# Ordering of GpSimd instructions around the preparation of the second batch's key and value buffers in the attention phase

A Trainium2 kernel in raw Bass, reviewed for correctness before it was run.

## The reference

~~~python
import numpy as np
import jax
import jax.numpy as jnp
def _softmax(x, axis=-1):
    return jax.nn.softmax(x, axis=axis)
def _gelu(x):
    return jax.nn.gelu(x, approximate=True)
def _silu(x):
    return jax.nn.silu(x)
def _sigmoid(x):
    return jax.nn.sigmoid(x)
def _layernorm(x, axis=-1, eps=1e-05):
    m = jnp.mean(x, axis=axis, keepdims=True)
    v = jnp.var(x, axis=axis, keepdims=True)
    return (x - m) / jnp.sqrt(v + eps)
def _scatter_add(tgt, idx, src, axis=0):
    return tgt.at[idx].add(src)
def _segment_sum(src, seg, n):
    return jax.ops.segment_sum(src, seg, n)
kernel_name = 'mk_seq_preln_d1_jaxref_r4_7a8758'
def setup_inputs(seed: int=0):
    np.random.seed(seed)
    _w = jnp.asarray
    def _L0_attn_setup():
        import jax, jax.numpy as jnp
        import numpy as np
        B, L, D = (2, 512, 256)
        H, HD = (16, 64)
        LD = 64
        key = jax.random.key(seed)
        ks = jax.random.split(key, 6)
        s = lambda fan_in: 1.0 / np.sqrt(fan_in)
        x_bld = jax.random.normal(ks[0], (B, L, D), dtype=jnp.float32)
        Wq = jax.random.normal(ks[1], (D, H, HD), dtype=jnp.float32) * s(D)
        Wkv_down = jax.random.normal(ks[2], (D, LD), dtype=jnp.float32) * s(D)
        Wk_up = jax.random.normal(ks[3], (LD, H, HD), dtype=jnp.float32) * s(LD)
        Wv_up = jax.random.normal(ks[4], (LD, H, HD), dtype=jnp.float32) * s(LD)
        Wout = jax.random.normal(ks[5], (H, HD, D), dtype=jnp.float32) * s(H * HD)
        return {'x_bld': x_bld, 'Wq': Wq, 'Wkv_down': Wkv_down, 'Wk_up': Wk_up, 'Wv_up': Wv_up, 'Wout': Wout}
    _L0_attn_in = _L0_attn_setup()
    def _L0_ffn_setup():
        import jax, jax.numpy as jnp
        import numpy as np
        H, I, E, NS, C = (256, 256, 6, 2, 2)
        TOPK = 2
        TEMP = 1.0
        EPS = 1e-06
        key = jax.random.key(seed)
        ks = jax.random.split(key, 20)
        sd = 0.02
        inp = {'x': jax.random.normal(ks[0], (4, 512, H), jnp.float32), 'router_W': jax.random.normal(ks[1], (C, H, E), jnp.float32) * sd, 'router_b': jax.random.normal(ks[2], (C, E), jnp.float32) * sd, 'gate_bias': jax.random.normal(ks[3], (C, E), jnp.float32) * sd, 'exp_Wup': jax.random.normal(ks[4], (E, H, I), jnp.float32) * sd, 'exp_bup': jnp.zeros((E, I), jnp.float32), 'exp_Wg': jax.random.normal(ks[5], (E, I, I), jnp.float32) * sd, 'exp_bg': jnp.zeros((E, I), jnp.float32), 'exp_Wdown': jax.random.normal(ks[6], (E, I, H), jnp.float32) * sd, 'exp_bdown': jnp.zeros((E, H), jnp.float32), 'share_Wup': jax.random.normal(ks[7], (H, NS * I), jnp.float32) * sd, 'share_bup': jnp.zeros((NS * I,), jnp.float32), 'share_Wg': jax.random.normal(ks[8], (I, I), jnp.float32) * sd, 'share_bg': jnp.zeros((I,), jnp.float32), 'share_Wdown': jax.random.normal(ks[9], (I, H), jnp.float32) * sd, 'share_bdown': jnp.zeros((H,), jnp.float32), 'norm_w': jnp.ones((C, H), jnp.float32)}
        return inp
    _L0_ffn_in = _L0_ffn_setup()
    _d = {'L0_attn_x_bld': _L0_attn_in['x_bld'], 'L0_attn_Wq': _L0_attn_in['Wq'], 'L0_attn_Wkv_down': _L0_attn_in['Wkv_down'], 'L0_attn_Wk_up': _L0_attn_in['Wk_up'], 'L0_attn_Wv_up': _L0_attn_in['Wv_up'], 'L0_attn_Wout': _L0_attn_in['Wout'], 'L0_ffn_router_W': _L0_ffn_in['router_W'], 'L0_ffn_router_b': _L0_ffn_in['router_b'], 'L0_ffn_gate_bias': _L0_ffn_in['gate_bias'], 'L0_ffn_exp_Wup': _L0_ffn_in['exp_Wup'], 'L0_ffn_exp_bup': _L0_ffn_in['exp_bup'], 'L0_ffn_exp_Wg': _L0_ffn_in['exp_Wg'], 'L0_ffn_exp_bg': _L0_ffn_in['exp_bg'], 'L0_ffn_exp_Wdown': _L0_ffn_in['exp_Wdown'], 'L0_ffn_exp_bdown': _L0_ffn_in['exp_bdown'], 'L0_ffn_share_Wup': _L0_ffn_in['share_Wup'], 'L0_ffn_share_bup': _L0_ffn_in['share_bup'], 'L0_ffn_share_Wg': _L0_ffn_in['share_Wg'], 'L0_ffn_share_bg': _L0_ffn_in['share_bg'], 'L0_ffn_share_Wdown': _L0_ffn_in['share_Wdown'], 'L0_ffn_share_bdown': _L0_ffn_in['share_bdown'], 'L0_ffn_norm_w': _L0_ffn_in['norm_w']}
    _x0 = _d['L0_attn_x_bld']
    _d['L0_attn_x_bld'] = jax.random.normal(jax.random.fold_in(jax.random.key(seed), 1), (2, 2048, 256), dtype=_x0.dtype)
    del _x0
    return _d
def reference(L0_attn_x_bld, L0_attn_Wq, L0_attn_Wkv_down, L0_attn_Wk_up, L0_attn_Wv_up, L0_attn_Wout, L0_ffn_router_W, L0_ffn_router_b, L0_ffn_gate_bias, L0_ffn_exp_Wup, L0_ffn_exp_bup, L0_ffn_exp_Wg, L0_ffn_exp_bg, L0_ffn_exp_Wdown, L0_ffn_exp_bdown, L0_ffn_share_Wup, L0_ffn_share_bup, L0_ffn_share_Wg, L0_ffn_share_bg, L0_ffn_share_Wdown, L0_ffn_share_bdown, L0_ffn_norm_w):
    def _L0_attn_ref(x_bld, Wq, Wkv_down, Wk_up, Wv_up, Wout):
        import jax, jax.numpy as jnp
        import numpy as np
        B, L, D = (2, 512, 256)
        H, HD = (16, 64)
        LD = 64
        q_blhd = jnp.einsum('bld,dhk->blhk', x_bld, Wq)
        latent_bll = jnp.einsum('bld,dc->blc', x_bld, Wkv_down)
        k_blhd = jnp.einsum('blc,chk->blhk', latent_bll, Wk_up)
        v_blhd = jnp.einsum('blc,chk->blhk', latent_bll, Wv_up)
        attn = jnp.einsum('bqhd,bkhd->bhqk', q_blhd, k_blhd) / jnp.sqrt(jnp.asarray(HD, dtype=x_bld.dtype))
        l = x_bld.shape[1]
        mask = (jnp.arange(l)[None, :] <= jnp.arange(l)[:, None])[None, None]
        neg_inf = jnp.finfo(attn.dtype).min
        attn = jax.nn.softmax(jnp.where(mask, attn, neg_inf), axis=-1)
        y_blhd = jnp.einsum('bhqk,bkhd->bqhd', attn, v_blhd)
        return jnp.einsum('bqhd,hdo->bqo', y_blhd, Wout)
    def _L0_ffn_ref(x, router_W, router_b, gate_bias, exp_Wup, exp_bup, exp_Wg, exp_bg, exp_Wdown, exp_bdown, share_Wup, share_bup, share_Wg, share_bg, share_Wdown, share_bdown, norm_w):
        import jax, jax.numpy as jnp
        import numpy as np
        H, I, E, NS, C = (256, 256, 6, 2, 2)
        TOPK = 2
        TEMP = 1.0
        EPS = 1e-06
        B, S, Hd = x.shape
        xf = x.reshape(-1, Hd)
        for j in range(C):
            residual = xf
            gate = (xf @ router_W[j] + router_b[j]) / TEMP
            biased = gate + gate_bias[j]
            _, ids = jax.lax.top_k(biased, TOPK)
            sel = (ids[:, :, None] == jnp.arange(E)[None, None, :]).any(axis=1)
            weights = jax.nn.softmax(jnp.where(sel, gate, -jnp.inf), axis=-1)
            h = jnp.einsum('nh,ehi->eni', xf, exp_Wup) + exp_bup[:, None, :]
            h = jax.nn.silu(jnp.einsum('eni,eij->enj', h, exp_Wg) + exp_bg[:, None, :]) * h
            eo = jnp.einsum('eni,eih->enh', h, exp_Wdown) + exp_bdown[:, None, :]
            combined = jnp.einsum('ne,enh->nh', weights, eo)
            s = (xf @ share_Wup + share_bup).reshape(-1, NS, I)
            s = jax.nn.silu(s @ share_Wg + share_bg) * s
            share_out = (s @ share_Wdown + share_bdown).sum(axis=1)
            z = combined + share_out
            y = residual + z
            y = y * jax.lax.rsqrt(jnp.mean(y * y, axis=-1, keepdims=True) + EPS) * norm_w[j]
            xf = y
        return xf.reshape(B, S, Hd)
    x = L0_attn_x_bld
    x = x + _L0_attn_ref(_layernorm(x, axis=-1), L0_attn_Wq, L0_attn_Wkv_down, L0_attn_Wk_up, L0_attn_Wv_up, L0_attn_Wout)
    x = x + _L0_ffn_ref(_layernorm(x, axis=-1), L0_ffn_router_W, L0_ffn_router_b, L0_ffn_gate_bias, L0_ffn_exp_Wup, L0_ffn_exp_bup, L0_ffn_exp_Wg, L0_ffn_exp_bg, L0_ffn_exp_Wdown, L0_ffn_exp_bdown, L0_ffn_share_Wup, L0_ffn_share_bup, L0_ffn_share_Wg, L0_ffn_share_bg, L0_ffn_share_Wdown, L0_ffn_share_bdown, L0_ffn_norm_w)
    return x
_drawn_inputs = setup_inputs
def setup_inputs(seed=0):
    import zlib
    import numpy as np
    out = dict(_drawn_inputs(seed))
    spreads = {'L0_ffn_exp_bup': (0.0, 0.8),
     'L0_ffn_exp_bg': (0.0, 0.8),
     'L0_ffn_exp_bdown': (0.0, 0.1),
     'L0_ffn_share_bup': (0.0, 0.8),
     'L0_ffn_share_bg': (0.0, 0.8),
     'L0_ffn_share_bdown': (0.0, 0.1),
     'L0_ffn_norm_w': (1.0, 0.2)}
    factors = {'L0_ffn_router_b': 6.295,
     'L0_ffn_gate_bias': 5.317,
     'L0_ffn_exp_Wup': 8.0,
     'L0_ffn_exp_Wg': 8.0,
     'L0_ffn_exp_Wdown': 8.0,
     'L0_ffn_share_Wup': 5.291,
     'L0_ffn_share_Wg': 6.877,
     'L0_ffn_share_Wdown': 5.138}
    for name, (base, spread) in spreads.items():
        noise = np.random.default_rng([zlib.crc32(name.encode()), seed]).standard_normal(out[name].shape)
        drawn = base * np.exp(spread * noise) if base else spread * noise
        out[name] = jnp.asarray(drawn.astype(out[name].dtype))
    for name, factor in factors.items():
        out[name] = (out[name] * factor).astype(out[name].dtype)
    return out
~~~

## The kernel before

This version failed with a data race:

~~~text
RaceCondition: Serialization hazard (Pool instruction with Q7 core 4 writing SBUF partitions 64-79 then Pool instruction with Q7 core 0 writing SBUF partitions 64-79): the earlier instruction is Pool instruction #529 and engine Pool is only synchronized with Pool instructions through #525 when the current instruction issues; two Q7 cores both reading, or both writing, the same 16 SBUF partitions at the same time can corrupt data and hang the Pool engine (seen on trn2 hardware). Make the Pool engine wait for the earlier instruction's completion before it issues the current one.
Earlier instruction:
I-25754 :  PL TensorTensor wait:S[a_latent_used]>=473 out=[dt.float32r@pl_set:[[4096, 128], [1, 512]]] in=[dt.float32@pr_set:[[4096, 128], [1, 512]], dt.float32@ph_set:[[4096, 128], [1, 512]]] op=AluOpType.subtract  update:S[a_lo_pool]++1
Current instruction:
I-25757 :  PL Memset wait:S[a_kept]>=512 out=[dt.float32@k_lo1_set+131072:[[2048, 1], [1, 2048]]] mode=Const constant=3212836864  update:S[a_filled]++1
~~~

Parts that the change does not touch are left out, as marked.

~~~python
from contextlib import ExitStack
import numpy as np
import concourse.bass as bass
from concourse import mybir
F32 = mybir.dt.float32
F32R = mybir.dt.float32r
ALU = mybir.AluOpType
ACT = mybir.ActivationFunctionType
AX = mybir.AxisListType
P = 128
B, L, D = 2, 2048, 256
H, HD, LD = 16, 64, 64
E, I = 6, 256
NE = 8
ROUNDS = 2
DT = D // P
BLK = 512
TPB = BLK // P
QB = L // BLK
KT = L // P
PAIRS = H // 2
NBLK = B * QB
SCALE = float(HD) ** -0.5
MASK = -1.0e30
LN_EPS, RMS_EPS = 1e-5, 1e-6
DMA = 16
SCORE_STEPS = [(qb, kt) for qb in range(QB) for kt in range(TPB * (qb + 1))]
MAX_STEPS = [(TPB * qb + j, c) for qb in range(QB) for j in range(TPB) for c in range(qb + 1)]
STEPS = len(SCORE_STEPS)
INVERT_AFTER = 8
DIVIDE_AFTER = 13
LAG = 5
RING = 8
PR_RING = 4
# ... lines 35 to 44 left out
def build_weights(nc, T, w, zero_rows):
    with ExitStack() as ctx:
        def sb(name, shape, dt=F32):
            return ctx.enter_context(nc.sbuf_tensor(name, shape, dt))
        names = ["qk_loaded", "vo_loaded", "d_loaded", "zeroed", "made", "m_ready", "n_ready", "hi_done", "lo_done",
                 "zero_set", "zero_stored"]
        S = {n: ctx.enter_context(nc.semaphore("w_" + n)) for n in names}
# ... lines 52 to 136 left out
TURNS = B * PAIRS
BANK_JOBS = [(1, "row", 0, 3), (5, "row", 1, 0), (8, "proj", 2, 0), (13, "row", 1, 1), (16, "proj", 2, 1),
             (25, "row", 1, 2), (28, "proj", 2, 2), (34, "proj", 2, 3), (41, "row", 1, 3),
             (45, "row", 2, 0), (53, "row", 2, 1), (65, "row", 2, 2)]
TOKEN_JOBS = [(20, "turn", 0, 0), (37, "turn", 0, 1), (49, "turn", 1, 0), (57, "turn", 1, 1),
              (61, "turn", 2, 0), (69, "turn", 2, 1), (73, "turn", 3, 0), (77, "turn", 3, 1)]
LATENT_JOBS = [(20, "lat", 0, 0), (37, "lat", 1, 0), (49, "lat", 2, 0), (57, "lat", 3, 0),
               (61, "value", 0, 0), (69, "value", 1, 0), (73, "value", 2, 0), (77, "value", 3, 0)]
MOMENTS_AT = {6: 0, 24: 1, 52: 2, 64: 3}
RSTD_AT = {8: 0, 26: 1, 54: 2, 66: 3}
NORM_AT = {14: 0, 32: 1, 58: 2, 70: 3}
SPLITS = [(6, 1, 3), (9, 2, 0), (17, 2, 1), (29, 2, 2), (44, 2, 3), (47, 3, 0), (54, 3, 1), (66, 3, 2)]
FIRST_ROWS = 3
FIRST_SPLITS = 7
FIRST_JOBS = QB + FIRST_ROWS
# ... lines 152 to 158 left out
JOBS = [turn_jobs(p) for p in range(TURNS)]
JOBS_BEFORE = [FIRST_JOBS + sum(len(j) for j in JOBS[:p]) for p in range(TURNS)]
ON_DVE = [s % STEPS in (10, 20, 30) for s in range(2 * STEPS)]
DVE_LOS, POOL_LOS = sum(ON_DVE), 2 * STEPS - sum(ON_DVE)
def los_before(s, on_dve):
    return sum(1 for t in range(s) if ON_DVE[t] == on_dve)
def same_bank_before(s):
# ... lines 166 to 171 left out
DIAGONALS = diagonals_before(2 * STEPS)
def block_end(qb):
    return 2 * (qb + 1) * (qb + 2) - 1
def build_attention(nc, T, x_in, y_dram, recip_rows, zero_rows, x_slots, m_kept, n_kept):
    with ExitStack() as ctx:
        def sb(name, shape, dt=F32):
            return ctx.enter_context(nc.sbuf_tensor(name, shape, dt))
        names = ["loaded0", "loaded1", "loaded2", "loaded3",
# ... lines 180 to 199 left out
                 "probs_hi",
                 "lo_dve", "lo_pool",
                 "latent_used",
                 "y_copied",
# ... lines 204 to 211 left out
        S = {n: ctx.enter_context(nc.semaphore("a_" + n)) for n in names}
# ... lines 213 to 237 left out
        SCORE_BANK, MAX_BANK, Y_BANK, BANK = 0, 3, 5, 7
        TURN_BANKS = [(0, 1), (2, 5)]
        LAT_BANK = 6
        START_JOBS = [("proj", 0), ("proj", 1), ("row", 0), ("proj", 2), ("row", 1), ("proj", 3), ("row", 2)]
# ... lines 242 to 260 left out
        NSPLITS = len(SPLITS)
# ... lines 262 to 281 left out
        def wait_lo(eng, p, s):
            if s < 0:
                p, s = p - 1, s + 2 * STEPS
            if ON_DVE[s]:
                eng.wait_ge(S["lo_dve"], DVE_LOS * p + los_before(s + 1, True))
            else:
                eng.wait_ge(S["lo_pool"], POOL_LOS * p + los_before(s + 1, False))
        def make_lo(eng, p, s, first, sem):
            qb, kt = SCORE_STEPS[s % STEPS]
# ... lines 291 to 296 left out
        with nc.Block() as block:
            @block.sync
            def _(sp):
# ... lines 300 to 338 left out
                def clear_slots(n):
                    rows = x_slots[n // 16].rearrange("r d -> (r d)").rearrange("(a p n) -> a p n", p=P, n=ZERO)
                    sp.dma_start(rows[n % 16], zero_rows).then_inc(S["cleared"], DMA)
                def turn(p, more, first=False):
                    for half in range(2):
                        for qb in range(QB):
# ... lines 345 to 381 left out
            def _(pe):
# ... lines 383 to 391 left out
                def row(qb, head, job):
# ... lines 393 to 397 left out
                    pe.transpose(ps[0:TPB, BANK, 0:P], mx[:, qb % 2, :], T["ident"][:, :]).then_inc(S["bank_made"], 1)
                def max_scores(half, m, split_no, n, seq, first=False):
                    i, c = MAX_STEPS[m]
                    if c == 0 and i % TPB == 0:
# ... lines 402 to 409 left out
                def scores(half, m, s, p, first, last):
# ... lines 411 to 419 left out
                    k = slice(kt * P, (kt + 1) * P)
                    pe.matmul(out, khs[p // PAIRS][:, k], qa[half][:, q], start=True, stop=False)
                    pe.matmul(out, kls[p // PAIRS][0:LD + 1, k], qc[half][:, q], start=False, stop=True).then_inc(S["scored"], 1)
                def use_latents(p, s):
                    half, m = s // STEPS, s % STEPS
# ... lines 425 to 427 left out
                    if ON_DVE[s]:
                        pe.wait_ge(S["lo_dve"], DVE_LOS * p + los_before(s + 1, True))
                    else:
                        pe.wait_ge(S["lo_pool"], POOL_LOS * p + los_before(s + 1, False))
                    if kt == 0:
                        n = 4 * half + qb
# ... lines 434 to 438 left out
                    v_hi, v_lo = vas[p // PAIRS], vcs[p // PAIRS]
                    pe.matmul(out, v_hi[:, kt, :], ph[:, b, 0:w], start=kt == 0, stop=False)
                    pe.matmul(out, v_lo[:, kt, :], ph[:, b, 0:w], start=False, stop=False)
                    pe.matmul(out, v_hi[:, kt, :], pl[:, b, 0:w], start=False,
                              stop=kt == TPB * (qb + 1) - 1).then_inc(S["latent_used"], 1)
                def turn_next(g, dt, job):
# ... lines 445 to 502 left out
                        pe.wait_ge(S["v_lo"], g)
                    terms = [(a, m, dt) for a, m in (("wd_hi", xh), ("wd_hi", xl), ("wd_lo", xh)) for dt in range(DT)]
                    for n, (a, m, dt) in enumerate(terms):
                        mm = pe.matmul(ps[:, LAT_BANK, :], T[a][:, dt, :], m[:, dt, c],
                                       start=n == 0, stop=n == len(terms) - 1)
                    mm.then_inc(S["lat"], 1)
                def turn_latents(g):
                    pe.wait_ge(S["lat_copied"], g + 1)
                    for j in range(TPB):
                        t = TPB * g + j
                        mm = pe.transpose(ps[:, LAT_BANK, j * LD:(j + 1) * LD], lat[:, t * P:(t + 1) * P],
                                          T["ident"][0:LD, 0:LD])
                    mm.then_inc(S["lat_turned"], 1)
                def start_project(g):
                    pe.wait_ge(S["x_lo"], DT * (g + 1))
                    project(0, g, project_job(g))
                turn_x(0)
                turn_x(1)
                start_project(0)
                latents(0)
                turn_latents(0)
                for g in range(QB):
                    if g:
                        row(g - 1, 0, first_row_job(g - 1))
                    early, late = first_max_steps(g)
                    for n, m in enumerate(early + late):
                        max_scores(0, m, g, m, 0, first=m < 2)
                        if n == 0 and g + 1 < QB:
                            start_project(g + 1)
                        if n == 1 and g + 1 < QB:
                            latents(g + 1)
                        if n == 2 and g + 2 < QB:
                            turn_x(g + 2)
                        if n == 3 and g + 1 < QB:
                            turn_latents(g + 1)
                pe.wait_ge(S["v_lo"], QB)
                pe.wait_ge(S["k_lo"], QB)
                pe.wait_ge(S["filled"], 3)
                turns(pe, turn)
                for s in range(2 * STEPS - LAG, 2 * STEPS):
                    use_latents(TURNS - 1, s)
            @block.scalar
            def _(act):
                def read_queries(pair, qb, job, first=False):
                    act.wait_ge(S["bank_made"], job + 1)
                    if not first:
                        act.wait_ge(S["q_hi"], 8 * (pair - 1) + 4 + qb + 1)
                        act.wait_ge(S["q_lo"], 8 * (pair - 1) + 4 + qb + 1)
                        act.wait_ge(S["q_copy"], 8 * (pair - 1) + 4 + qb + 1)
                    act.activation(q_raw[:, BLK * qb:BLK * (qb + 1)], ps[:, BANK, :], ACT.Copy).then_inc(S["bank_read"], 1)
                def read_row(head, half, qb, job):
                    act.wait_ge(S["bank_made"], job + 1)
                    if not isinstance(head, int) or head >= 1:
                        act.wait_ge(S[f"row_in{qb}"], DMA * head)
                    act.activation(max_rows[:, qb, :], ps[0:TPB, BANK, 0:P], ACT.Copy).then_inc(S["bank_read"], 1)
                    act.wait_ge(S["bank_read"], job + 1)
                    act.dma_start(f32(qc[half][LD:LD + 1, BLK * qb:BLK * (qb + 1)]),
                                  f32(max_rows[:, qb, :])).then_inc(S[f"row_in{qb}"], DMA)
                def copy_queries(half, qb, read, scored):
                    if read is not None:
                        act.wait_ge(S["bank_read"], read)
                    if scored is not None:
                        act.wait_ge(S["scored"], scored)
                    c = slice(BLK * qb, BLK * (qb + 1))
                    act.activation(qc[half][0:LD, c], q_raw[half * LD:(half + 1) * LD, c], ACT.Copy).then_inc(S["q_copy"], 1)
                def x_hi_next(g, dt, job):
                    act.wait_ge(S["bank_made"], job + 1)
                    act.activation(xh[:, dt, BLK * g:BLK * (g + 1)], ps[:, BANK, :], ACT.Copy).then_inc(S["x_hi"], 1)
                def latents_hi_next(g, job):
                    c = slice(BLK * g, BLK * (g + 1))
                    act.wait_ge(S["bank_made"], job + 1)
                    if g == 0:
                        act.wait_ge(S["staged"], 2 * DMA * PAIRS)
                        act.wait_ge(S["kept"], DMA * KEPT)
                    act.activation(khs[1][:, c], ps[:, BANK, :], ACT.Copy).then_inc(S["k_hi"], 1)
                    act.activation(lat_next[:, c], ps[0:LD, BANK, :], ACT.Copy).then_inc(S["lat_copied"], 1)
                def values_hi_next(g, job):
                    act.wait_ge(S["bank_made"], job + 1)
                    if g == 0:
                        act.wait_ge(S["filled"], 6)
                    act.activation(vas[1][:, TPB * g:TPB * (g + 1), 0:LD],
                                   ps[:, BANK, 0:TPB * LD].rearrange("p (t c) -> p t c", c=LD), ACT.Copy).then_inc(S["v_hi"], 1)
                def copy_sums(p, half, qb):
                    act.wait_ge(S["latent_used"], 2 * STEPS * p + STEPS * half + block_end(qb) + 1)
                    if not isinstance(p, int) or 2 * p + half >= 1:
                        act.wait_ge(S[f"stored{qb}"], DMA * (2 * p + half))
                    act.activation(y[:, qb, :], ps[:, Y_BANK + qb % 2, :], ACT.Copy).then_inc(S["y_copied"], 1)
                def turn(p, first, last):
                    for s in range(2 * STEPS):
                        block_jobs(copy_sums, s, LAG + 1, p, first)
                        qb, kt = SCORE_STEPS[s % STEPS]
                        w = BLK - P * max(0, kt - TPB * qb)
                        if is_diagonal(s):
                            act.wait_ge(S["masked"], DIAGONALS * p + diagonals_before(s + 1))
                        else:
                            act.wait_ge(S["scored"], 2 * STEPS * p + s + 1)
                        src = ps[:, SCORE_BANK + s % 3, 0:w]
                        if not (first and s < PR_RING):
                            wait_lo(act, p, s - PR_RING)
                        act.activation(pr[:, s % PR_RING, 0:w], src, ACT.Exp).then_inc(S["probs"], 1)
                        if not (first and s < RING):
                            act.wait_ge(S["latent_used"], 2 * STEPS * p + s - RING + 1)
                        act.activation(ph[:, s % RING, 0:w], src, ACT.Exp).then_inc(S["probs_hi"], 1)
                        for job, (_, kind, head, jqb) in jobs_at(s, p):
                            if kind == "row":
                                read_row(2 * p + head, head % 2, jqb, job)
                            elif kind == "proj":
                                read_queries(p + 1, jqb, job)
                            elif kind == "turn":
                                x_hi_next(head, jqb, job)
                            elif kind == "lat":
                                latents_hi_next(head, job)
                            else:
                                values_hi_next(head, job)
                        for n, (_, head, jqb) in splits_at(s, last):
                            copy_queries(head % 2, jqb, *split_waits(p, head, jqb, first))
                def x_hi(g):
                    act.wait_ge(S["turned"], g + 1)
                    for dt in range(DT):
                        act.activation(xh[:, dt, BLK * g:BLK * (g + 1)], ps[:, TURN_BANKS[g % 2][dt], :],
                                       ACT.Copy).then_inc(S["x_hi"], 1)
                def latents_hi(g):
                    c = slice(BLK * g, BLK * (g + 1))
                    act.wait_ge(S["lat"], g + 1)
                    act.activation(kh[:, c], ps[:, LAT_BANK, :], ACT.Copy).then_inc(S["k_hi"], 1)
                    act.activation(lat[:, c], ps[0:LD, LAT_BANK, :], ACT.Copy).then_inc(S["lat_copied"], 1)
                def values_hi(g):
                    act.wait_ge(S["lat_turned"], g + 1)
                    act.activation(va[:, TPB * g:TPB * (g + 1), 0:LD],
                                   ps[:, LAT_BANK, 0:TPB * LD].rearrange("p (t c) -> p t c", c=LD),
                                   ACT.Copy).then_inc(S["v_hi"], 1)
                def start_group(g):
                    read_queries(0, g, project_job(g), first=True)
                    latents_hi(g)
                    copy_queries(0, g, project_job(g) + 1, None)
                x_hi(0)
                x_hi(1)
                start_group(0)
                values_hi(0)
                for g in range(QB):
                    if g:
                        read_row(0, 0, g - 1, first_row_job(g - 1))
                    if g + 1 < QB:
                        start_group(g + 1)
                    if g + 2 < QB:
                        x_hi(g + 2)
                    if g + 1 < QB:
                        values_hi(g + 1)
                for n in range(QB, FIRST_SPLITS):
                    copy_queries(1, n - QB, project_job(n - QB) + 1, None)
                turns(act, turn)
                late_jobs(copy_sums, LAG + 1)
            @block.gpsimd
            def _(pool):
                def split_lo(half, qb, no, los=None):
                    if los is not None:
                        pool.wait_ge(S["lo_pool"], los)
                    c = slice(BLK * qb, BLK * (qb + 1))
                    hi, lo = slice(half * LD, (half + 1) * LD), slice((1 - half) * LD, (2 - half) * LD)
                    pool.wait_ge(S["q_hi"], no + 1)
                    pool.tensor_tensor(qa[half][lo, c], q_raw[hi, c], f32(qa[half][hi, c]),
                                       ALU.subtract).then_inc(S["q_lo"], 1)
                    pool.wait_ge(S["q_lo"], no + 1)
                def turn(p, first, last):
                    for s in range(2 * STEPS):
                        if not ON_DVE[s]:
                            make_lo(pool, p, s, first, S["lo_pool"])
                        for n, (_, head, qb) in splits_at(s, last):
                            split_lo(head % 2, qb, FIRST_SPLITS + NSPLITS * p + n,
                                     POOL_LOS * p + los_before(s + 1, False))
                        if p == PAIRS - 2 and s in RSTD_AT:
                            rstd_next(RSTD_AT[s])
                        if p == PAIRS - 2 and s == 0:
                            pool.wait_ge(S["staged"], 2 * DMA * PAIRS)
                            pool.wait_ge(S["kept"], DMA * KEPT)
                            fill(1)
                def rstd_next(g):
                    pool.wait_ge(S["mean"], KT + TPB * (g + 1))
                    pool.tensor_scalar(mv_next[:, :, 1:2], mv_next[:, :, 1:2], LN_EPS, None, ALU.add).then_inc(S["var"], 1)
                    pool.wait_ge(S["var"], QB + g + 1)
                    pool.tensor_tensor(mv_next[:, :, 1:2], mv_next[:, :, 1:2], T["minus_half"][:, 0:TPB, None],
                                       ALU.pow).then_inc(S["rstd"], 1)
                def fill(seq):
                    pool.memset(f32(kls[seq][LD:LD + 1, :]), -1.0).then_inc(S["filled"], 1)
                    pool.wait_ge(S["filled"], 3 * seq + 1)
                    pool.memset(f32(vas[seq][:, :, LD:P]), 1.0).then_inc(S["filled"], 1)
                    pool.memset(f32(vcs[seq][:, :, LD:P]), 0.0).then_inc(S["filled"], 1)
                def rstd(g):
                    ts = slice(TPB * g, TPB * (g + 1))
                    pool.wait_ge(S["mean"], TPB * (g + 1))
                    pool.tensor_scalar(ve[:, ts, :], mv[:, ts, 1:2], LN_EPS, None, ALU.add).then_inc(S["var"], 1)
                    pool.wait_ge(S["var"], g + 1)
                    pool.tensor_tensor(rs[:, ts, :], ve[:, ts, :], T["minus_half"][:, 0:TPB, None],
                                       ALU.pow).then_inc(S["rstd"], 1)
                def keys_lo(g):
                    c = slice(BLK * g, BLK * (g + 1))
                    pool.wait_ge(S["lat_copied"], g + 1)
                    pool.tensor_tensor(kl[0:LD, c], lat[:, c], f32(kh[0:LD, c]), ALU.subtract).then_inc(S["k_lo"], 1)
                    pool.wait_ge(S["k_lo"], g + 1)
                fill(0)
                rstd(0)
                rstd(1)
                rstd(2)
                for g in range(QB):
                    pool.wait_ge(S["rstd"], QB if g >= 2 else QB - 1)
                    split_lo(0, g, g)
                    if g == 1:
                        rstd(QB - 1)
                    keys_lo(g)
                for n in range(QB, FIRST_SPLITS):
                    split_lo(1, n - QB, n)
                turns(pool, turn)
            @block.vector
            def _(dve):
                def split_hi(half, qb, read, scored):
                    dve.wait_ge(S["bank_read"], read)
                    if scored is not None:
                        dve.wait_ge(S["scored"], scored)
                    c = slice(BLK * qb, BLK * (qb + 1))
                    hi = slice(half * LD, (half + 1) * LD)
                    dve.tensor_copy(qa[half][hi, c], q_raw[hi, c]).then_inc(S["q_hi"], 1)
                def mask_scores(p, s):
                    src = ps[:, SCORE_BANK + s % 3, 0:P]
                    dve.wait_ge(S["scored"], 2 * STEPS * p + s + 1)
                    dve.tensor_tensor(src, src, T["mask_kq"][:, :], ALU.add).then_inc(S["masked"], 1)
                def invert(p, half, qb):
                    dve.wait_ge(S["sums_in"], DMA * (8 * p + 4 * half + qb + 1))
                    dve.reciprocal(sums[:, qb, :], sums[:, qb, :]).then_inc(S["recip"], 1)
                def divide(p, half, qb):
                    dve.wait_ge(S["recip_in"], DMA * (8 * p + 4 * half + qb + 1))
                    dve.tensor_tensor(y[0:LD, qb, :], y[0:LD, qb, :], rec[:, qb, :], ALU.mult).then_inc(S["normed"], 1)
                def turn(p, first, last):
                    for s in range(2 * STEPS):
                        half, m = s // STEPS, s % STEPS
                        if is_diagonal(s):
                            mask_scores(p, s)
                        if not (last and half == 1):
                            qb = MAX_STEPS[m][0] // TPB
                            h2, q2 = (half + 1, qb - 2) if qb >= 2 else (half, qb + 2)
                            made = rows_to(p, h2, q2)
                            read_max(m, STEPS + 2 * STEPS * p + s, 8 * p + 4 * (half + 1) + qb, made)
                        for n, (_, head, qb) in splits_at(s, last):
                            split_hi(head % 2, qb, *split_waits(p, head, qb, first))
                        if s and ON_DVE[s - 1]:
                            make_lo(dve, p, s - 1, first, S["lo_dve"])
                        block_jobs(invert, s, INVERT_AFTER, p, first)
                        block_jobs(divide, s, DIVIDE_AFTER, p, first)
                        if p == PAIRS - 2 and s in MOMENTS_AT:
                            moments_next(MOMENTS_AT[s])
                        if p == PAIRS - 2 and s in NORM_AT:
                            norm_next(NORM_AT[s])
                        for job, (_, kind, head, jqb) in jobs_at(s - 1, p) if s else jobs_at(2 * STEPS - 1, p - 1) if p else ():
                            if kind == "turn":
                                x_lo_next(head, jqb)
                            elif kind == "lat":
                                keys_lo_next(head)
                            elif kind == "value":
                                values_lo_next(head)
                def moments_next(g):
                    dve.wait_ge(S[f"loaded{g}"], 2 * DMA)
                    if g:
                        dve.wait_ge(S["x_normed"], KT + TPB * g)
                    for j in range(0, TPB, 2):
                        n = KT + TPB * g + j
                        dve.wait_ge(S["mean"], n)
                        for k in range(2):
                            dve.bn_stats(st_next[:, k, :], x_next[:, TPB * (g % 2) + j + k, :]).then_inc(S["stats"], 1)
                        for k in range(2):
                            dve.wait_ge(S["stats"], n + k + 1)
                            dve.bn_aggr(mv_next[:, j + k, :], st_next[:, k, :]).then_inc(S["mean"], 1)
                def norm_next(g):
                    dve.wait_ge(S["rstd"], QB + g + 1)
                    for j in range(TPB):
                        row = x_next[:, TPB * (g % 2) + j, :]
                        dve.tensor_scalar(row, row, mv_next[:, j, 0:1], mv_next[:, j, 1:2],
                                          ALU.subtract, ALU.mult).then_inc(S["x_normed"], 1)
                def x_lo_next(g, dt):
                    dve.wait_ge(S["x_hi"], DT * (QB + g) + dt + 1)
                    o = (slice(None), dt, slice(BLK * g, BLK * (g + 1)))
                    dve.tensor_tensor(xl[o], ps[:, BANK, :], f32(xh[o]), ALU.subtract).then_inc(S["bank_read"], 1)
                def keys_lo_next(g):
                    dve.wait_ge(S["lat_copied"], QB + g + 1)
                    c = slice(BLK * g, BLK * (g + 1))
                    dve.tensor_tensor(kls[1][0:LD, c], ps[0:LD, BANK, :], f32(khs[1][0:LD, c]), ALU.subtract).then_inc(S["bank_read"], 1)
                def values_lo_next(g):
                    dve.wait_ge(S["v_hi"], QB + g + 1)
                    o = (slice(None), slice(TPB * g, TPB * (g + 1)), slice(0, LD))
                    dve.tensor_tensor(vcs[1][o], ps[:, BANK, 0:TPB * LD].rearrange("p (t c) -> p t c", c=LD),
                                      f32(vas[1][o]), ALU.subtract).then_inc(S["bank_read"], 1)
                def read_max(m, n, block_no, made):
                    i, c = MAX_STEPS[m]
                    j, qb = i % TPB, i // TPB
                    src = ps[:, MAX_BANK + m % 2, :]
                    dst = part[:, qb % 2, j, c:c + 1] if qb else mx[:, 0, j:j + 1]
                    dve.wait_ge(S["max_scored"], n + 1)
                    if qb == 0 and j == 0 and made is not None:
                        dve.wait_ge(S["bank_made"], made)
                    w = BLK if c < qb else P * (j + 1)
                    if c == qb:
                        dve.tensor_tensor(src[:, w - P:w], src[:, w - P:w], T["mask_qk"][:, :],
                                          ALU.add).then_inc(S["max_masked"], 1)
                        dve.wait_ge(S["max_masked"], TPB * block_no + j + 1)
                    ins = dve.tensor_reduce(dst, src[:, 0:w], AX.X, ALU.max)
                    ins.then_inc(S["max_read"], 1)
                    if j == TPB - 1 and c == qb and qb:
                        dve.wait_ge(S["max_read"], n + 1)
                        if made is not None:
                            dve.wait_ge(S["bank_made"], made)
                        dve.tensor_reduce(mx[:, qb % 2, :], part[:, qb % 2, :, 0:qb + 1], AX.X,
                                          ALU.max).then_inc(S["block_max"], 1)
                def moments(g):
                    ts = range(TPB * g, TPB * (g + 1))
                    dve.wait_ge(S[f"loaded{g}"], DMA)
                    for t in ts:
                        dve.bn_stats(st[:, t, :], x[:, t, :]).then_inc(S["stats"], 1)
                    for t in ts:
                        dve.wait_ge(S["stats"], t + 1)
                        dve.bn_aggr(mv[:, t, :], st[:, t, :]).then_inc(S["mean"], 1)
                def norm(g):
                    dve.wait_ge(S["rstd"], g + 1)
                    for t in range(TPB * g, TPB * (g + 1)):
                        dve.tensor_scalar(x[:, t, :], x[:, t, :], mv[:, t, 0:1], rs[:, t, :],
                                          ALU.subtract, ALU.mult).then_inc(S["x_normed"], 1)
                def x_lo(g):
                    for dt in range(DT):
                        dve.wait_ge(S["x_hi"], DT * g + dt + 1)
                        o = (slice(None), dt, slice(BLK * g, BLK * (g + 1)))
                        dve.tensor_tensor(xl[o], ps[:, TURN_BANKS[g % 2][dt], :], f32(xh[o]), ALU.subtract).then_inc(S["x_lo"], 1)
                def values_lo(g):
                    dve.wait_ge(S["v_hi"], g + 1)
                    o = (slice(None), slice(TPB * g, TPB * (g + 1)), slice(0, LD))
                    dve.tensor_tensor(vc[o], ps[:, LAT_BANK, 0:TPB * LD].rearrange("p (t c) -> p t c", c=LD),
                                      f32(va[o]), ALU.subtract).then_inc(S["v_lo"], 1)
                moments(0)
                norm(0)
                moments(1)
                x_lo(0)
                norm(1)
                moments(2)
                x_lo(1)
                split_hi(0, 0, project_job(0) + 1, None)
                values_lo(0)
                for g in range(QB):
                    if g + 2 < QB:
                        norm(g + 2)
                    early, late = first_max_steps(g)
                    made = first_row_job(g - 2) + 1 if g >= 2 else None
                    for m in early:
                        read_max(m, m, g, made)
                    if g + 1 < QB:
                        split_hi(0, g + 1, project_job(g + 1) + 1, None)
# ... lines 854 to 868 left out
def shared_tensors(nc, ctx):
    def sb(name, shape, dt=F32):
        return ctx.enter_context(nc.sbuf_tensor(name, shape, dt))
    return {
        "ps": ctx.enter_context(nc.psum_tensor("ps", [P, 8, BLK], F32)),
# ... lines 874 to 876 left out
def attention_tensors(nc, ctx, nn):
    def sb(name, shape, dt=F32):
        return ctx.enter_context(nc.sbuf_tensor(name, shape, dt))
# ... lines 880 to 891 left out
TOP = 2
I32 = mybir.dt.int32
JT = QB * TPB
TILES = (TOP * L - E) // P + E
SLOTS = TILES * P
ZERO = SLOTS * D // (16 * P)
KEPT = 4 * PAIRS
PREP = ["share_up", "share_gate0", "share_gate1", "share_down"] + [f"{k}{e}" for e in range(E) for k in ("up", "gate")] + [
    f"down{e}" for e in range(E)]
SPLIT = {name: n + 1 for n, name in enumerate(PREP)}
LATE = (14, 15)
def build_tokens(nc, W, F, w, x_v, out_v, y_v, x_slots, e_slots, acc_dram, x1_dram):
    with ExitStack() as ctx:
# ... lines 905 to 923 left out
        S = {n: ctx.enter_context(nc.semaphore("f_" + n)) for n in names}
# ... lines 925 to 928 left out
        DN = E * 2 * D
# ... lines 930 to 952 left out
        T_BANK, DOWN_BANK, COUNT_BANK = 6, 4, 2
        TU, TX, TG, TD = 0, 2, 4, 6
# ... lines 955 to 971 left out
        with nc.Block() as block:
# ... lines 973 to 1138 left out
            def _(pe):
# ... lines 1140 to 1317 left out
                def tile_bias(out, t, cols):
                    pick = F["pick"][:, t // TILES % 2, t % TILES:t % TILES + 1].broadcast_to([P, P])
                    return pe.matmul(out, pick, W["bias"][:, cols], start=True, stop=False)
                def tile_up(t):
                    pe.wait_ge(S["t_hi"], t + 1)
# ... lines 1323 to 1328 left out
                    for n, (x, b, dt) in enumerate(terms):
                        mm = pe.matmul(out, tx[:, t % 2, x, dt, :], wu[:, b, bass.ds(expert[t], 1), dt, :],
                                       start=False, stop=n == len(terms) - 1)
                    mm.then_inc(S["t_up"], 1)
                def turn_gated(t):
# ... lines 1334 to 1343 left out
                def tile_down(t):
# ... lines 1345 to 1356 left out
                    for n, (x, b, it) in enumerate(terms):
                        mm = pe.matmul(out, tg[:, t % 2, x, it, :], b[:, bass.ds(expert[t], 1), it, :],
                                       start=False, stop=n == len(terms) - 1)
                    mm.then_inc(S["t_down"], 1)
                    del expert[t]
# ... lines 1362 to 2084 left out
FILLS = 6 + TILES + 2
ROUTE_STEPS, ASSIGN_STEPS = 13, 21
# ... lines 2087 to 2092 left out
def build_mixture(nc, W, w, y_dram, x_slots, out):
    e_slots = [nc.dram_tensor(f"e_slots{b}", [SLOTS, D], F32).ap() for b in range(B)]
    acc_dram = nc.dram_tensor("acc_shared", [2 * NBLK, P, TPB, D], F32).ap()
    x1_dram = nc.dram_tensor("x1_kept", [NBLK, P, TPB, D], F32).ap()
    with ExitStack() as ctx:
        def sb(name, shape, dt=F32):
            return ctx.enter_context(nc.sbuf_tensor(name, shape, dt))
        W = dict(W)
# ... lines 2101 to 2113 left out
        F = {"yy": sb("yy", [P, 2, 4, BLK], F32R), "xt": sb("xt", [P, 2, DT, BLK], F32R), "gg": sb("gg", [P, 2, 2, BLK], F32R),
# ... lines 2115 to 2137 left out
def build(nc, w, out):
    y_dram = nc.dram_tensor("y_latent", [B, QB, P, PAIRS, BLK], F32).ap()
    recip_rows = nc.dram_tensor("recip_rows", [QB, P, TPB], F32).ap()
    zero_rows = nc.dram_tensor("zero_rows", [P, ZERO], F32).ap()
    m_kept = nc.dram_tensor("m_kept", [2, PAIRS, P, DT * P], F32).ap()
    n_kept = nc.dram_tensor("n_kept", [2, PAIRS, P, D], F32).ap()
    x_slots = [nc.dram_tensor(f"x_slots{b}", [SLOTS, D], F32).ap() for b in range(B)]
    with ExitStack() as ctx:
        T = shared_tensors(nc, ctx)
        with ExitStack() as attention:
            A = dict(T) | attention_tensors(nc, attention, T["nn"])
# ... lines 2149 to 2151 left out
def kernel(L0_attn_x_bld, L0_attn_Wq, L0_attn_Wkv_down, L0_attn_Wk_up, L0_attn_Wv_up, L0_attn_Wout,
# ... lines 2153 to 2178 left out
    arrays = {n: np.ascontiguousarray(v) for n, v in arrays.items()}
    nc = bacc.Bacc("TRN2", target_bir_lowering=False, num_devices=1)
    w = {n: nc.dram_tensor("in_" + n, v.shape, mybir.dt.from_np(v.dtype), kind="ExternalInput").ap() for n, v in arrays.items()}
    out = nc.dram_tensor("out", (B, L, D), F32, kind="ExternalOutput").ap()
# ... lines 2183 to 2186 left out
~~~

## The change

During turn `PAIRS - 2` the kernel prepares a second set of key and value tensors, so that the second batch can start without a gap. GpSimd writes the constant parts with `fill(1)`: the -1 row of `kls[1]`, the ones of `vas[1]` and the zeros of `vcs[1]`. The change makes GpSimd wait for its own probability remainder of step 0 before the first of these memsets. The one-partition memset at partition 64 then no longer overlaps the preceding 128-partition subtract.

~~~diff
--- before.py
+++ after.py
@@ -674,8 +674,9 @@
                             rstd_next(RSTD_AT[s])
                         if p == PAIRS - 2 and s == 0:
                             pool.wait_ge(S["staged"], 2 * DMA * PAIRS)
                             pool.wait_ge(S["kept"], DMA * KEPT)
+                            pool.wait_ge(S["lo_pool"], POOL_LOS * p + los_before(1, False))
                             fill(1)
                 def rstd_next(g):
                     pool.wait_ge(S["mean"], KT + TPB * (g + 1))
                     pool.tensor_scalar(mv_next[:, :, 1:2], mv_next[:, :, 1:2], LN_EPS, None, ALU.add).then_inc(S["var"], 1)
~~~

## The check

The check is the build for the chip, then a run in the instruction-level simulator with its race detector on. The run must end, and the outputs must be finite and agree with the reference within bounds. The ways it can end:

A. it passes
B. a data race: two accesses to the same memory (SBUF, PSUM or DRAM) that nothing orders, a PSUM bank conflict among them
C. a semaphore race: a wait that different increments can meet, or an increment or clear that is not ordered with a wait and can change what the wait sees
D. deadlock or hang: instructions wait on each other for ever, whether the build finds the cycle, the simulator stops, or the run times out
E. NaN or inf turns up in an output or on the way
F. wrong values: finite, but they differ from the reference by more than the check allows
G. a read of memory that was never written or still holds another tile's data, or an access out of bounds
H. the build refuses the kernel: no space, an operand or instruction that the hardware rules do not allow, or a check of the builder such as low-precision accumulation
I. the chip stops the program with an error

## The review, before the run

**The reported pair.** The earlier instruction is `make_lo` at p=6, s=0. Its wait `latent_used>=473` equals 80·6+0−8+1. It writes `pl` on 128 partitions, so Q7 core 4 writes 64-79. The memset of `kls[1][LD:LD+1, :]` has one partition at 64, and the report gives it to core 0. The Trainium skill's "GPSIMD Engine Reference" says consecutive Pool instructions are no barrier between cores, so a completion wait is needed.

**Is the new count right?** STEPS is 4+8+12+16 = 40. `ON_DVE` takes 6 of 80 steps, so `POOL_LOS` is 74. The wait is 74·6 + `los_before(1, False)` = 444+1 = 445. Step 0 is not on DVE, so its remainder is the 445th `lo_pool` increment. A smaller value would miss it and a larger one would hang. Only Pool's `make_lo` increments `lo_pool`, so no other increment can meet the wait.

**Does it cover everything older?** The report says Pool was synchronized through #525. That is four before #529 and matches the `PR_RING` wait through ACT, so the detector treats completion as a prefix. Reaching #529 covers #526-#528 as well. No split (first at 6) and no `rstd_next` (first at 8) falls on s=0.

**Inside and after `fill(1)`.** `filled` is 3 after `fill(0)`. The row memset makes it 4, and `pool.wait_ge(S["filled"], 3 * seq + 1)` waits for 4 before the 128-partition memsets. Those, and `make_lo` at s=1, use each core's own partitions. ACT's `filled>=6` matches the final total.

**Other Pool instructions that move across cores.** `split_lo` reads one half and writes the other. It first waits `lo_pool` through the current step and afterwards waits its own `q_lo`. No split step (6, 9, 17, 29, 44, 47, 54, 66) is a DVE step. At 54 and 66 the split has finished before `rstd_next`. The `rstd_next` calls at 8 and 26 are followed by a remainder that the next split waits for. Safe.

**Deadlock from the new wait.** Pool waits on an instruction it has already issued, whose inputs do not depend on `fill(1)`. The `staged` and `kept` waits were met in the previous run, because the memset issued.

**Code the previous run did not reach.**
- `moments_next`: `mean` and `stats` continue from KT=16. `st_next` is reused only after `mean>=n`, and `mv_next` only after `x_normed>=KT+TPB*g`. Safe.
- `rstd_next`: `var` and `rstd` continue from QB=4. Pool steps 8, 26, 54, 66 lie between the DVE moments (6, 24, 52, 64) and norms (14, 32, 58, 70), so the order goes forward.
- `xh`/`xl` overwrite: projections of pair 7 read blocks at 8, 16, 28, 34. The turns that overwrite them start at 20, 49, 61, 73, each later than its block's read.
- Bank 7 in turns 6 and 7: job steps are distinct. DVE reads only after ACT's `x_hi`, `lat_copied` or `v_hi`, then gives one `bank_read` per job. No bank conflict is visible.
- Keys: latent jobs at 20, 37, 49, 57 of turn 7 precede the steps where the next head's maxima would need blocks 0-3 (40, 44, 52, 64).
- `kls[1]` row: Pool to ACT by `filled>=6`, to DVE by `v_hi`, then to PE through `bank_read`, if PE waits on it as the job scheme implies.

Numerics are unchanged, since the edit only adds a wait.

**Least trust.** The second batch's handover in turns 6 and 7, above all the sync engine's reloads behind `loaded2` and `loaded3` and PE's waits in `turn_next`. Those lines are not shown. A reload placed too late, or a missing wait before a buffer is reused, would appear only now. The token phase is also mostly hidden.

Chances: A 0.63, B 0.15, C 0.05, D 0.06, E 0.01, F 0.05, G 0.03, H 0.01, I 0.01.

Forecast: A.

## The result

The version passed the check. It also gave the right result on a Trainium2 chip.

## Why

**The repaired pair.** Two runs that differ by one line decide this. Without the line the check stopped at the 128-partition subtract into `pl`, followed by the memset of `kls[1][LD:LD+1, :]`. With it the check passed.

The subtract's own wait, `a_latent_used>=473`, is 80·6+0−8+1, so it belongs to turn 6, step 0. Core 4 writes partitions 64-79 there. The report gives the memset's write at partition 64 to core 0, so the cores' own order does not help.

`pool.wait_ge(S["lo_pool"], POOL_LOS * p + los_before(1, False))` waits for 74·6+1 = 445. Steps 10, 20, 30, 50, 60 and 70 go to DVE, which leaves Pool 74 increments per turn. Step 0 of turn 6 is therefore number 445.

**How narrow the count is.** With `los_before(0, False)` the wait is for 444. The previous turn already meets that, so the race would remain (not run). With 446, Pool would stop before `fill(1)` for an increment that its own `make_lo` issues at step 1, later in the same stream. That is a deadlock (not run). At 445 the awaited instruction comes earlier in Pool's stream and does not depend on `fill(1)`.

**Older Pool work.** The report counts synchronization as a prefix, "through #525". Waiting on #529 therefore also covers #526 to #528. The passing run agrees with this.

**Inside `fill(1)`.** `pool.wait_ge(S["filled"], 3 * seq + 1)` waits for 4, which is the three of `fill(0)` plus the row memset. It separates core 0's write at partition 64 from the 128-partition memsets that follow. Without it the same kind of hazard would be expected between those memsets (not run).

**Queries that change halves.** `split_lo` reads one half of the partitions and writes the other. In the turns it first waits `lo_pool` through the current step, and it ends with `pool.wait_ge(S["q_lo"], no + 1)`. Both sides of a cross-core access are closed. The `rstd_next` work at steps 8, 26 and 54 precedes later remainders that the next split waits for.

**Consumers of the fill.** `values_hi_next` waits `filled` at 6, the total of both fills, before ACT writes `vas[1]`.

**Not settled line by line.** The code after the old stopping point, meaning the rest of turns 6 and 7, the second batch and the token phase, held in the passing run and gave the right result on the chip. Which waits protect the reloads of the second batch, and PE's part of the bank-7 jobs, stand in lines left out above.

## On a chip

A simulator pass shows that the detector found no unordered pair among the Pool accesses it modelled, while on a chip the eight cores drift apart in their own time, so one right result there could also come from an unordered program that was lucky. This version was right on a Trainium2 chip as well. The point about the cores rests on the Trainium skill's "GPSIMD Engine Reference" and on the race message, which says such overlaps can corrupt data and hang the engine.

## The review in hindsight

The forecast was right. The deciding step was the count: "74·6 + `los_before(1, False)` = 444+1 = 445", set beside the report's `latent_used>=473`, which placed the subtract at turn 6, step 0. With that, the wait was shown to name exactly the reported instruction, and one that Pool had already issued, which closed both the race and the deadlock.

The review then looked for the next Pool pair of the same kind, in `fill(1)`, `split_lo` and `rstd_next`, and found a completion wait at each. It also read the report's "through #525" as a prefix, so that one wait covers the older remainders too.

Its reserve about the code the earlier run had not reached was fair, since much of that code is left out. No real flaw shows.

## What to carry to other kernels

When such a wait is added, count the increments up to the named instruction: one too few can leave the race, and one too many can make the engine wait for its own later work. Then check the other Pool instructions whose start partition or half changes, because a detector that stops at the first hazard has not judged the code behind it.
